# Two-layer transformer decoder with cross-attention, mixture-of-experts and quantised feed-forward

A Trainium2 kernel in Tile, and a series of changes to it. Each change is traced through the code, then its result is given.

The kernel runs two decoder layers over 2048 tokens, held as four groups of 512 in `self.x`, with the transposed copies in `self.xT`. TensorE does projections, scores and transposes into PSUM; `wide` tiles take two slots of two banks, `bank` tiles three slots and `acc` tiles one slot. VectorE and ScalarE move PSUM results to SBUF in turn through `evac`, and ScalarE applies the exponentials. In `l1_attn` queries and keys are split into a high and a low float32r part, and `ahead` computes row maxima some chunks before `weights` and `mix` use them. Semaphores and slot waits are generated from the tile accesses, so a slot is reused only after all accesses to the earlier tile have ended.

## The inputs

The reference program's inputs, by name, type and shape:

~~~text
x: float32 [2, 1024, 256]
ctx_1024: float32 [2, 64, 256]
mask_BxSxS2_bk1: bool [2, 1024, 64]
L0_attn_w_q: float32 [16, 256, 64]
L0_attn_w_k: float32 [16, 256, 64]
L0_attn_w_v: float32 [16, 256, 64]
L0_attn_w_o: float32 [1024, 256]
L0_xattn_W_kv: float32 [256, 512]
L0_xattn_b_kv: float32 [512]
L0_xattn_W_q: float32 [256, 256]
L0_xattn_b_q: float32 [256]
L0_xattn_W1: float32 [256, 1024]
L0_xattn_b1: float32 [1024]
L0_xattn_W2: float32 [1024, 256]
L0_xattn_b2: float32 [256]
L0_ffn_Wr: float32 [256, 8]
L0_ffn_br: float32 [8]
L0_ffn_W1: float32 [8, 256, 1024]
L0_ffn_b1: float32 [8, 1024]
L0_ffn_W2: float32 [8, 1024, 256]
L0_ffn_b2: float32 [8, 256]
L1_attn_W_qkv: float32 [256, 768]
L1_attn_b_qkv: float32 [768]
L1_attn_W_proj: float32 [256, 256]
L1_attn_b_proj: float32 [256]
L1_xattn_wq: float32 [256, 256]
L1_xattn_wk: float32 [256, 256]
L1_xattn_wv: float32 [256, 256]
L1_xattn_wo: float32 [256, 256]
L1_ffn_clip_x: float32 [1]
L1_ffn_clip_down: float32 [1]
L1_ffn_w_gate: float32 [704, 256]
L1_ffn_w_up: float32 [704, 256]
L1_ffn_w_down: float32 [256, 704]
~~~

## The kernel

This version passes the check below. Parts that the changes do not touch are left out, as marked.

~~~python
from contextlib import ExitStack
import concourse.bass as bass
import concourse.tile as tile
from concourse import mybir, bass_isa
from concourse.masks import make_identity
from concourse._compat import with_exitstack
F32 = mybir.dt.float32
BF16 = mybir.dt.bfloat16
U8 = mybir.dt.uint8
F32R = mybir.dt.float32r
I32 = mybir.dt.int32
AF = mybir.ActivationFunctionType
ALU = mybir.AluOpType
AX = mybir.AxisListType
P = 128
B, S, D = 2, 1024, 256
T = B * S
NG = 4
GT = T // NG
SK = 64
E = 8
EPS = 1e-5
QMAX = 127.0
MAGIC = 12582912.0
R_XK, R_XQ, R_XB1, R_MB1, R_LQ, R_LK = 0, 2, 4, 12, 76, 78
class Decoder:
    def __init__(self, ctx, tc, t):
        self.ctx, self.tc, self.nc, self.t = ctx, tc, tc.nc, t
        self.n_evac = 0
        pool = lambda name, bufs, **kw: ctx.enter_context(tc.tile_pool(name=name, bufs=bufs, **kw))
        self.const = pool("const", 1)
        self.wp = pool("weights", 4)
        self.xp = pool("x", 6)
        self.rp = pool("r", 4)
        self.sm = pool("small", 4)
        self.ps_s = pool("ps_s", 2, space=bass.MemoryType.PSUM)
        self.ps_t = pool("ps_t", 3, space=bass.MemoryType.PSUM)
        self.ps_a = pool("ps_a", 1, space=bass.MemoryType.PSUM)
    def wide(self):
        return self.ps_s.tile([P, 2, 512], F32, tag="s", name="wide")
    def bank(self):
        return self.ps_t.tile([P, 512], F32, tag="t", name="bank")
    def acc(self):
        return self.ps_a.tile([P, 512], F32, tag="a", name="acc")
    def evac(self, out, in_, scale=None):
        nc = self.nc
        self.n_evac += 1
        if self.n_evac % 2:
            if scale is None:
                nc.vector.tensor_copy(out, in_)
            else:
                nc.vector.tensor_scalar(out, in_, scale, None, ALU.mult)
        elif scale is None:
            nc.scalar.copy(out, in_)
        else:
            nc.scalar.activation(out, in_, AF.Copy, scale=scale)
    def weight(self, src, parts, cols):
        w = self.wp.tile([P, 2048], F32, tag="w", name="w")
        v = w[:, : parts * cols].rearrange("p (a c) -> p a c", a=parts)
        if src is not None:
            self.nc.sync.dma_start(v, src)
        return v
    def setup(self):
        nc, t, const = self.nc, self.t, self.const
        self.ident = const.tile([P, P], F32, name="ident")
        make_identity(nc, self.ident)
        self.identb = const.tile([P, P], BF16, name="identb")
        nc.vector.tensor_copy(self.identb, self.ident)
        self.nhalf = const.tile([P, 4], F32, name="nhalf")
        nc.gpsimd.memset(self.nhalf, -0.5)
        self.x = []
        for g in range(NG):
            xg = self.xp.tile([P, 4, D], F32, tag="x", name="xg")
# ... lines 74 to 76 left out
            )
            self.x.append(xg)
        rows = const.tile([P, P], F32, name="rows")
        nc.gpsimd.memset(rows, 0.0)
        q = nc.scalar
        q.dma_start(rows[R_XK : R_XK + 2, :], t["L0_xattn_b_kv"][0:D].rearrange("(r c) -> r c", c=P))
# ... lines 83 to 91 left out
        self.cols = const.tile([P, P], F32, name="cols")
        nc.vector.tensor_copy(self.cols, ps[:, 0:P])
        def row(name, src, n):
            r = const.tile([P, n], F32, name=name)
            q.dma_start(r, src.partition_broadcast(P))
            return r
# ... lines 98 to 102 left out
        self.clip = const.tile([P, 2], F32, name="clip")
        q.dma_start(self.clip[:, 0:1], t["L1_ffn_clip_x"].partition_broadcast(P))
        q.dma_start(self.clip[:, 1:2], t["L1_ffn_clip_down"].partition_broadcast(P))
        self.mb2 = const.tile([E, D], F32, name="mb2")
        q.dma_start(self.mb2, t["L0_ffn_b2"])
        ctxn = const.tile([P, D], F32, name="ctxn")
# ... lines 109 to 112 left out
        self.ctxT = const.tile([P, 2, P], F32, name="ctxT")
        nc.vector.tensor_copy(self.ctxT.rearrange("p a c -> p (a c)"), ps[:, 0 : 2 * P])
    def transposed(self, xg):
        nc = self.nc
        xT = self.xp.tile([P, 2, GT], F32, tag="xT", name="xT")
        for c in range(2):
            ps = self.bank()
            for i in range(4):
                nc.tensor.transpose(
                    ps[:, i * P : (i + 1) * P], xg[:, i, c * P : (c + 1) * P], self.ident
                )
            self.evac(xT[:, c, :], ps)
        return xT
    def layernorm(self, r):
        nc = self.nc
        mv = self.sm.tile([P, 4, 2], F32, tag="mv", name="mv")
        for i in range(4):
            st = self.sm.tile([P, 6], F32, tag="st", name="st")
            nc.vector.bn_stats(st, r[:, i, :])
            nc.vector.bn_aggr(mv[:, i, :], st)
        ve = self.sm.tile([P, 4], F32, tag="ve", name="ve")
        nc.vector.tensor_scalar(ve, mv[:, :, 1], EPS, None, ALU.add)
        rstd = self.sm.tile([P, 4], F32, tag="rstd", name="rstd")
        nc.gpsimd.tensor_tensor(rstd, ve, self.nhalf, ALU.pow)
        x = self.xp.tile([P, 4, D], F32, tag="x", name="xg")
        for i in range(4):
            nc.vector.tensor_scalar(
                x[:, i, :], r[:, i, :], mv[:, i, 0:1], rstd[:, i : i + 1], ALU.subtract, ALU.mult
            )
        return x
    def attention(self, b, pools, G, hp, wq, wk, wv, xT, scale, bq=None, bk=None, bv=None):
        nc = self.nc
        st = P // hp
        ptp, pp, qkp, vp, aop = pools
        aoT = aop.tile([P, G, S], F32, tag="aoT", name="aoT")
        units = []
        for g in range(G):
            for qb in range(4):
                for j in range(0, hp, 2):
                    units.append((g, qb, j))
        made = {}
        def project(g):
            cols = slice(g * P, (g + 1) * P)
            out = []
            for w, bias, by in ((wq, bq, scale), (wk, bk, None)):
                d = qkp.tile([P, S], F32, tag="qk", name="qk")
                ps = self.wide()
                for blk in range(2):
                    for c in range(2):
                        nc.tensor.matmul(
                            ps[:, blk, :], lhsT=w[:, c, cols], rhs=xT[2 * b + blk][:, c, :],
                            start=c == 0, stop=c == 1,
                        )
                flat = ps.rearrange("p a c -> p (a c)")
                if bias is None:
                    self.evac(d, flat, by)
                else:
                    nc.vector.tensor_scalar(
                        d, flat, self.cols[:, bias + g : bias + g + 1], by or 1.0, ALU.add, ALU.mult
                    )
                out.append(d)
            v = vp.tile([P, 8, P], F32, tag="v", name="v")
            ps = self.wide().rearrange("p a (k c) -> p (a k) c", c=P)
            for kt in range(8):
                for c in range(2):
                    nc.tensor.matmul(
                        ps[:, kt, :],
                        lhsT=xT[2 * b + kt // 4][:, c, (kt % 4) * P : (kt % 4 + 1) * P],
                        rhs=wv[:, c, cols], start=c == 0, stop=c == 1,
                    )
            if bv is None:
                self.evac(v, ps)
            else:
                nc.vector.tensor_tensor(
                    v, ps, bv[:, cols].unsqueeze(1).to_broadcast([P, 8, P]), ALU.add
                )
            return (*out, v)
        def softmax(unit, qt):
            g, qb, j = unit
            qT, kT, _ = made[g]
            q0 = qb * 256 + qt * P
            sc = [self.wide(), self.wide()]
            for kb in range(2):
# ... lines 196 to 202 left out
            for h in range(2):
                nm = self.sm.tile([P, 1], F32, tag="nm", name="nm")
                nc.vector.tensor_reduce(nm, sc[h], AX.XY, ALU.max, negate=True)
                p = pp.tile([P, S], F32, tag="p", name="p")
                sum_ = self.sm.tile([P, 1], F32, tag="sum", name="sum")
# ... lines 208 to 210 left out
                rs = self.sm.tile([P, 1], F32, tag="rs", name="rs")
# ... lines 212 to 214 left out
            return out
        def turn(p, pT, qt):
            for half in range(2):
                ps = self.bank()
                for k in range(4):
                    kt = half * 4 + k
                    nc.tensor.transpose(
                        ps[:, k * P : (k + 1) * P], p[:, kt * P : (kt + 1) * P], self.ident
                    )
                self.evac(
                    pT[:, half * 4 : half * 4 + 4, qt * P : (qt + 1) * P],
                    ps.rearrange("p (k q) -> p k q", q=P),
                )
        state = {}
        def finish(unit, qt, probs):
            g, qb, j = unit
            if qt == 0:
                state["pT"] = [ptp.tile([P, 8, 256], F32, tag="pT", name="pT") for _ in range(2)]
# ... lines 233 to 260 left out
    def projected(self, aT, wo, nchunk, i0):
        ps = self.acc().rearrange("p (i d) -> p i d", i=2)
        for i in range(2):
            for c in range(nchunk):
                self.nc.tensor.matmul(
                    ps[:, i, :], lhsT=aT[:, c, (i0 + i) * P : (i0 + i + 1) * P], rhs=wo[:, c, :],
                    start=c == 0, stop=c == nchunk - 1,
                )
        return ps
    def after_attention(self, b, aoT, wo, G, residual):
        for h in range(2):
            g = 2 * b + h
            r = self.rp.tile([P, 4, D], F32, tag="r", name="r")
            for i in range(0, 4, 2):
                ps = self.projected(aoT, wo, G, h * 4 + i)
                residual(g, i, r[:, i : i + 2, :], ps)
            self.x[g] = self.layernorm(r)
    def attention_pools(self, s):
        return [
            s.enter_context(self.tc.tile_pool(name=n, bufs=k))
            for n, k in (("pT", 3), ("p", 3), ("qk", 4), ("v", 2), ("aoT", 1))
        ]
# ... lines 283 to 295 left out
        def residual(g, i, r, ps):
            nc.vector.scalar_tensor_tensor(
                r.rearrange("p i d -> p (i d)"),
                self.x[g][:, i : i + 2, :].rearrange("p i d -> p (i d)"), 2.0,
                ps.rearrange("p i d -> p (i d)"), ALU.mult, ALU.add,
            )
# ... lines 302 to 310 left out
    def l0_xattn(self):
# ... lines 312 to 316 left out
        with ExitStack() as s:
            one = s.enter_context(self.tc.tile_pool(name="xa1", bufs=1))
            two = s.enter_context(self.tc.tile_pool(name="xa2", bufs=2))
            kT = one.tile([P, 2, P], F32, name="xkT")
            v = one.tile([SK, B, D], F32, name="xv")
# ... lines 322 to 345 left out
            for g in range(NG):
                b = g // 2
                xT = self.xT[g]
                xb = self.rp.tile([P, 4, D], F32, tag="r", name="r")
# ... lines 350 to 352 left out
                qT = two.tile([P, 2, GT], F32, name="xqT")
# ... lines 354 to 372 left out
                nm = self.sm.tile([P, 4], F32, tag="nm4", name="nm4")
                nc.vector.tensor_reduce(nm, sc, AX.X, ALU.max, negate=True)
                p = two.tile(wide4, F32, name="xp")
                nc.vector.tensor_tensor(p, sc, nm.unsqueeze(2).to_broadcast(wide4), ALU.add)
                nc.scalar.activation(p, p, AF.Exp)
                sum_ = self.sm.tile([P, 4], F32, tag="sum4", name="sum4")
                nc.vector.tensor_reduce(sum_, p, AX.X, ALU.add)
                rs = self.sm.tile([P, 4], F32, tag="rs4", name="rs4")
# ... lines 381 to 385 left out
                pT = two.tile([SK, GT], F32, name="xpT")
                self.evac(pT, ps[0:SK, :])
                ps = self.wide()
                for m in range(2):
                    nc.tensor.matmul(
                        ps[:, m, :], lhsT=v[:, b, m * P : (m + 1) * P], rhs=pT, start=True, stop=True
                    )
                oT = two.tile([P, 2, GT], F32, name="xoT")
                self.evac(oT, ps)
                hT = two.tile([P, 8, GT], F32, name="xhT")
                for f in range(0, 8, 2):
# ... lines 397 to 403 left out
                    for k in range(2):
                        nc.scalar.activation(
                            hT[:, f + k, :], ps[:, k, :], AF.Gelu,
                            bias=self.cols[:, R_XB1 + f + k : R_XB1 + f + k + 1],
                        )
                for i in range(0, 4, 2):
                    ps = self.projected(hT, w2, 8, i)
                    nc.vector.tensor_tensor(xb[:, i : i + 2, :], ps, xb[:, i : i + 2, :], ALU.add)
                self.x[g] = self.layernorm(xb)
                nxT.append(self.transposed(self.x[g]))
            self.xT = nxT
    def entmax(self, pool):
        nc, t = self.nc, self.t
        NT = T // P
        full = [P, NT, E]
        wr = pool.tile([P, 2, E], F32, name="wr")
        nc.sync.dma_start(wr, t["L0_ffn_Wr"].rearrange("(c p) e -> p c e", p=P))
        ps = self.acc()[:, 0 : NT * E].rearrange("p (n e) -> p n e", e=E)
        for n in range(NT):
            for c in range(2):
# ... lines 424 to 427 left out
        xs = pool.tile(full, F32, name="xs")
        nc.vector.tensor_tensor(xs, ps, self.br.unsqueeze(1).to_broadcast(full), ALU.add)
        nc.vector.tensor_scalar(xs, xs, 0.5, None, ALU.mult)
        small = lambda name: pool.tile([P, NT], F32, name=name)
        mx, lo, dm, tau, f_lo, sum_, pr = map(small, ("mx", "lo", "dm", "tau", "flo", "esum", "pr"))
        u = pool.tile(full, F32, name="u")
        p = pool.tile(full, F32, name="gates")
        def power(at):
            nc.vector.tensor_tensor(u, xs, at.unsqueeze(2).to_broadcast(full), ALU.subtract)
            nc.vector.scalar_tensor_tensor(p, u, 0.0, u, ALU.max, ALU.mult)
            nc.vector.tensor_reduce(sum_, p, AX.X, ALU.add)
        nc.vector.tensor_reduce(mx, xs, AX.X, ALU.max)
        nc.vector.tensor_scalar(lo, mx, -1.0, None, ALU.add)
        nc.vector.tensor_scalar(dm, mx, -((1.0 / E) ** 0.5), None, ALU.add)
        nc.vector.tensor_tensor(dm, dm, lo, ALU.subtract)
        power(lo)
        nc.vector.tensor_scalar(f_lo, sum_, -1.0, None, ALU.add)
        for _ in range(25):
            nc.vector.tensor_scalar(dm, dm, 0.5, None, ALU.mult)
            nc.vector.tensor_tensor(tau, lo, dm, ALU.add)
            power(tau)
# ... lines 449 to 455 left out
    def l0_ffn(self):
        nc, t = self.nc, self.t
        with ExitStack() as s:
            one = s.enter_context(self.tc.tile_pool(name="moe1", bufs=1))
            two = s.enter_context(self.tc.tile_pool(name="moe2", bufs=3))
            gates = self.entmax(one)
            accs = []
            def begin():
                gT = one.tile([E, T], F32, name="gT")
# ... lines 465 to 471 left out
                for g in range(NG):
                    a = self.rp.tile([P, 4, D], F32, tag="r", name="r")
                    for i in range(0, 4, 2):
                        ps = self.acc().rearrange("p (i d) -> p i d", i=2)
                        for k in range(2):
                            n = g * 4 + i + k
# ... lines 478 to 483 left out
                        )
                    accs.append(a)
            def hidden(e, g, w1):
                hT = two.tile([P, 8, GT], F32, name="mhT")
                for f in range(0, 8, 2):
# ... lines 489 to 495 left out
                    for k in range(2):
                        col = R_MB1 + e * 8 + f + k
                        bias = self.cols[:, col : col + 1]
                        if f == 0 and k == 0:
                            nc.vector.tensor_scalar(
                                hT[:, f + k, :], ps[:, k, :], bias, 0.0, ALU.add, ALU.max
                            )
                        else:
                            nc.scalar.activation(hT[:, f + k, :], ps[:, k, :], AF.Relu, bias=bias)
                return hT
            def gather(e, g, hT, w2):
                if not accs:
                    begin()
                for i in range(0, 4, 2):
                    ps = self.projected(hT, w2, 8, i)
                    for k in range(2):
                        a = accs[g][:, i + k, :]
                        nc.vector.scalar_tensor_tensor(
                            a, ps[:, k, :], gates[:, g * 4 + i + k, e : e + 1], a, ALU.mult, ALU.add
                        )
            last = None
            for e in range(E):
                w1 = self.weight(t["L0_ffn_W1"][e].rearrange("(c p) f -> p c f", p=P), 2, 4 * D)
                w2 = self.weight(t["L0_ffn_W2"][e].rearrange("(f p) d -> p f d", p=P), 8, D)
                for g in range(NG):
                    hT = hidden(e, g, w1)
                    if last is not None:
                        gather(*last)
                    last = (e, g, hT, w2)
# ... lines 525 to 528 left out
    def l1_attn(self):
# ... lines 530 to 532 left out
        with ExitStack() as s:
            pool = lambda n, k: s.enter_context(self.tc.tile_pool(name=n, bufs=k))
            one, qkp, stp, ptp, rawp = pool("la1", 1), pool("qk", 1), pool("st", 2), pool("pT", 8), pool("raw", 2)
            eye = one.tile([P, 32], F32, name="eye32")
            nc.vector.tensor_reduce(
# ... lines 538 to 540 left out
            for name, at in (("qh", (0, 2)), ("ql", (1, 3)), ("kh", (0, 1)), ("kl", (2, 3))):
                f = one.tile([P, P], F32, name=f"sel_{name}")
                nc.gpsimd.memset(f, 0.0)
                for k in at:
                    nc.gpsimd.tensor_copy(
                        f.rearrange("p (a k i) -> p a k i", a=2, k=4)[:, :, k, :],
                        eye.rearrange("p (a i) -> p a i", a=2),
                    )
                sel[name] = one.tile([P, P], F32R, name=f"selr_{name}")
                nc.vector.tensor_copy(sel[name], f)
            ones = one.tile([P, P], F32R, name="onesr")
            f = one.tile([P, P], F32, name="onesf")
            nc.gpsimd.memset(f, 1.0)
            nc.vector.tensor_copy(ones, f)
            cz = []
            for k in range(2):
                z = one.tile([P, 4, 2, 64], F32, name=f"cz{k}")
                nc.gpsimd.memset(z, 0.0)
                cz.append(z)
            def project(b, m):
                parts = {}
                for name, lo, bias in (("q", 0, R_LQ), ("k", D, R_LK)):
                    ps = self.wide()
                    for blk in range(2):
                        for c in range(2):
                            nc.tensor.matmul(
                                ps[:, blk, :], lhsT=w[:, c, lo + m * P : lo + (m + 1) * P],
                                rhs=self.xT[2 * b + blk][:, c, :], start=c == 0, stop=c == 1,
                            )
                    flat = ps.rearrange("p a c -> p (a c)")
                    col = self.cols[:, bias + m : bias + m + 1]
                    both = self.wp.tile([P, 2 * S], F32, tag="w", name="w")
                    x, top = both[:, :S], both[:, S:].bitcast(I32)
                    nc.scalar.activation(x, flat, AF.Identity, bias=col)
                    nc.vector.tensor_scalar(top, x.bitcast(I32), -4096, None, ALU.bitwise_and)
                    hi = qkp.tile([P, S], F32R, name=f"{name}h")
                    nc.scalar.copy(hi, top.bitcast(F32))
                    rest = qkp.tile([P, S], F32R, name=f"{name}l")
                    nc.gpsimd.tensor_tensor(rest, x, top.bitcast(F32), ALU.subtract)
                    parts[name + "h"], parts[name + "l"] = hi, rest
                return parts
            def values(b):
                v = qkp.tile([P, 8, 288], F32, name="v")
                nc.gpsimd.memset(v, 1.0)
                heads = v[:, :, 0:272].rearrange("p k (h i) -> p k h i", i=17)
                for k in range(0, 8, 4):
                    ps = self.wide()
                    for kt in range(k, k + 4):
                        o = ps.rearrange("p a (i c) -> p (a i) c", c=D)[:, kt - k, :]
                        for c in range(2):
                            nc.tensor.matmul(
                                o, lhsT=self.xT[2 * b + kt // 4][:, c, (kt % 4) * P : (kt % 4 + 1) * P],
                                rhs=w[:, c, 2 * D : 3 * D], start=c == 0, stop=c == 1,
                            )
                    for kt in range(k, k + 4):
                        o = ps.rearrange("p a (i c) -> p (a i) c", c=D)[:, kt - k, :]
                        nc.vector.tensor_tensor(
                            heads[:, kt, :, 0:16], o.rearrange("p (h i) -> p h i", i=16),
                            self.lbv.rearrange("p (h i) -> p h i", i=16), ALU.add,
                        )
                return v
            def stacks(parts, jp):
                j = jp % 4
                rows = slice(32 * j, 32 * j + 32)
                out = []
                for name in ("q", "k"):
                    ps = self.wide()
                    for blk in range(2):
                        for k, half in enumerate("hl"):
                            nc.tensor.matmul(
                                ps[:, blk, :], lhsT=sel[name + half][rows, :],
                                rhs=parts[name + half][rows, blk * 512 : (blk + 1) * 512],
                                start=k == 0, stop=k == 1,
                            )
                    st = stp.tile([P, S], F32R, tag=name, name=f"{name}st", bufs=3)
                    self.evac(st, ps.rearrange("p a c -> p (a c)"))
                    out.append(st)
                return out
            state = {}
            def maxima(qk, qb, qt):
                qst, kst = qk
                if qt == 0:
                    state["nm"] = self.sm.tile([P, 4, 2], F32, tag="nm8", name="nm8")
                q0 = qb * 512 + qt * P
                sc = [self.wide(), self.wide()]
                for kb in range(2):
                    for a in range(2):
                        rows = slice(64 * a, 64 * a + 64)
                        nc.tensor.matmul(
                            sc[a][:, kb, :], lhsT=qst[rows, q0 : q0 + P],
                            rhs=kst[rows, kb * 512 : (kb + 1) * 512], start=True, stop=True,
                        )
                for a in range(2):
                    nc.vector.tensor_reduce(
                        state["nm"][:, qt, a : a + 1], sc[a], AX.XY, ALU.max, negate=True
                    )
            def shifts(n):
                nm, z = state["nm"], cz[n % 2]
                hi = self.sm.tile([P, 4, 2], F32R, tag="nmh", name="nmh")
                nc.vector.tensor_copy(hi, nm)
                nc.vector.tensor_copy(z[:, :, :, 0], hi.bitcast(F32))
                nc.vector.tensor_tensor(z[:, :, :, 1], nm, hi.bitcast(F32), ALU.subtract)
                ps = self.bank()
                for qt in range(4):
# ... lines 645 to 647 left out
                c = stp.tile([P, 512], F32R, tag="c", name="c")
                self.evac(c, ps)
                return c
            def weights(qk, qb, c, kt, pT):
                qst, kst = qk
                ps = [self.bank(), self.bank()]
                for a in range(2):
                    rows = slice(64 * a, 64 * a + 64)
                    nc.tensor.matmul(
                        ps[a], lhsT=kst[rows, kt * P : (kt + 1) * P],
                        rhs=qst[rows, qb * 512 : (qb + 1) * 512], start=True, stop=False,
                    )
                for a in range(2):
                    rows = slice(64 * a, 64 * a + 64)
                    nc.tensor.matmul(ps[a], lhsT=ones[rows, :], rhs=c[rows, :], start=False, stop=True)
                for a in range(2):
                    nc.scalar.activation(pT[a], ps[a], AF.Exp, scale=0.25)
            def mix(v, jp, kt, pT, av):
                for a in range(2):
                    h = 2 * jp + a
                    o = 32 * (h % 4)
                    nc.tensor.matmul(
                        av[o : o + 32, :], lhsT=v[:, kt, 17 * h : 17 * h + 32], rhs=pT[a],
                        start=kt == 0, stop=kt == 7, tile_position=(0, o),
                    )
            def quotient(av, a_tok, quad):
                raw = rawp.tile([P, 512], F32, tag="raw", name="raw")
                self.evac(raw, av)
                ps = self.bank().rearrange("p (t h i) -> p t h i", t=4, h=4)
                for qt in range(4):
                    nc.tensor.transpose(
                        ps[:, qt].rearrange("p h i -> p (h i)"), raw[:, qt * P : (qt + 1) * P], self.ident
                    )
                rz = self.sm.tile([P, 4, 4], F32, tag="rz", name="rz")
                nc.vector.reciprocal(rz, ps[:, :, :, 16])
                nc.vector.tensor_tensor(
                    a_tok[:, :, quad, :].rearrange("p t (h i) -> p t h i", i=16), ps[:, :, :, 0:16],
                    rz.unsqueeze(3).to_broadcast([P, 4, 4, 16]), ALU.mult,
                )
            nxT = [None] * NG
            def output(b, qb, a_tok):
                g = 2 * b + qb
                aT = rawp.tile([P, 2, GT], F32, tag="aT", name="aT")
                for c in range(2):
                    ps = self.bank()
                    for i in range(4):
                        nc.tensor.transpose(
                            ps[:, i * P : (i + 1) * P],
                            a_tok[:, i, 2 * c : 2 * c + 2, :].rearrange("p a i -> p (a i)"), self.ident,
                        )
                    self.evac(aT[:, c, :], ps)
                r = self.rp.tile([P, 4, D], F32, tag="r", name="r")
                for i in range(0, 4, 2):
                    ps = self.projected(aT, wo, 2, i)
                    rv = r[:, i : i + 2, :]
                    nc.gpsimd.tensor_tensor(
                        rv, self.x[g][:, i : i + 2, :], self.lbp.unsqueeze(1).to_broadcast([P, 2, D]), ALU.add
                    )
                    nc.vector.tensor_tensor(rv, ps, rv, ALU.add)
                self.x[g] = self.layernorm(r)
                nxT[g] = self.transposed(self.x[g])
            for b in range(B):
                parts, v = project(b, 0), values(b)
                a_tok = [rawp.tile([P, 4, 4, 64], F32, tag="a_tok", name="a_tok") for _ in range(2)]
                steps = [(2 * quad + k, qb) for quad in range(4) for qb in range(2) for k in range(2)]
                qk = {0: stacks(parts, 0)}
                chunks = [(jp, qb, qt) for jp, qb in steps for qt in range(4)]
                at = 0
                def ahead(upto):
                    nonlocal at, parts
                    while at < min(upto, len(chunks)):
                        jp, qb, qt = chunks[at]
                        if jp not in qk:
                            if jp == 4:
                                parts = project(b, 1)
                            qk[jp] = stacks(parts, jp)
                        maxima(qk[jp], qb, qt)
                        at += 1
                        if qt == 3:
                            made[jp, qb] = shifts(at // 4)
                made = {}
                ahead(6)
                late = []
                for n, (jp, qb) in enumerate(steps):
                    if jp % 2 == 0:
                        av = self.acc()
                    for kt in range(8):
                        pT = [ptp.tile([P, 512], F32, tag="pT", name="pT") for _ in range(2)]
                        weights(qk[jp], qb, made[jp, qb], kt, pT)
                        if kt % 2 == 0:
                            ahead(4 * n + 7 + kt // 2)
                        late.append((v, jp, kt, pT, av))
                        if len(late) > 2:
                            mix(*late.pop(0))
                    while late:
                        mix(*late.pop(0))
                    if jp % 2 == 1:
                        quotient(av, a_tok[qb], jp // 2)
                for qb in range(2):
                    output(b, qb, a_tok[qb])
            self.xT = nxT
    def l1_xattn(self):
        nc, t = self.nc, self.t
        H = 16
        with ExitStack() as s:
            one = s.enter_context(self.tc.tile_pool(name="lx1", bufs=1))
            two = s.enter_context(self.tc.tile_pool(name="lx2", bufs=2))
            mask = one.tile([P, T // P, SK], U8, name="mask")
# ... lines 756 to 758 left out
            keep = one.tile([P, T // P, SK], U8, name="keep")
            nc.vector.tensor_scalar(keep, mask, 0.0, None, ALU.is_equal)
            wT = []
            for name in ("wq", "wk", "wv", "wo"):
                w = two.tile([P, 2, D], F32, name="lxw")
# ... lines 764 to 771 left out
                v = one.tile([P, 2, D], F32, name=f"lx{name}T")
                self.evac(v.rearrange("p a c -> p (a c)"), ps)
                wT.append(v)
            wqT, wkT, wvT, woT = wT
            ofhead = one.tile([P, 8], F32, name="ofhead")
# ... lines 777 to 786 left out
            kT = one.tile([P, 2, P], F32, name="lxkT")
            self.evac(kT.rearrange("p a c -> p (a c)"), ps[:, 0 : 2 * P])
            kblk = one.tile([P, B, 2, 8, SK], F32, name="kblk")
# ... lines 790 to 797 left out
            twice = one.tile([P, 2, B, 2, SK], F32, name="twice")
# ... lines 799 to 810 left out
            vblk = one.tile([P, B, H, 16], F32, name="vblk")
            nc.gpsimd.memset(vblk, 0.0)
            for k in range(2):
                rows = slice(k * SK, (k + 1) * SK)
# ... lines 815 to 820 left out
            for g in range(NG):
                b = g // 2
                xT = self.xT[g]
                qT = two.tile([P, 2, GT], F32, name="lxqT")
# ... lines 825 to 832 left out
                pT = two.tile([P, 8, GT], F32, name="lxpT")
                for i in range(4):
                    p = two.tile(wide, F32, name="lxp", bufs=3)
                    nc.gpsimd.memset(p, -1e10)
                    ps = self.wide()
                    for m in range(2):
# ... lines 839 to 846 left out
                    nm = self.sm.tile([P, H], F32, tag="nmh", name="nmh")
# ... lines 848 to 850 left out
                    sum_ = self.sm.tile([P, H], F32, tag="sumh", name="sumh")
                    nc.vector.tensor_reduce(sum_, p, AX.X, ALU.add)
                    rs = self.sm.tile([P, H], F32, tag="rsh", name="rsh")
                    nc.vector.reciprocal(rs, sum_)
                    nc.gpsimd.tensor_tensor(p, p, rs.unsqueeze(2).to_broadcast(wide), ALU.mult)
                    for half in range(2):
                        tp = self.bank()
# ... lines 858 to 863 left out
                        self.evac(
                            pT[:, half * 4 : half * 4 + 4, i * P : (i + 1) * P],
                            tp.rearrange("p (k q) -> p k q", q=P),
                        )
                aoT = two.tile([P, 2, GT], F32, name="lxaoT")
                for c in range(2):
                    av = self.acc()
                    for k in range(4):
                        m = c * 4 + k
                        nc.tensor.matmul(
                            av[32 * k : 32 * k + 32, :],
                            lhsT=vblk[:, b, 2 * m : 2 * m + 2, :].rearrange("p h i -> p (h i)"),
                            rhs=pT[:, m, :], start=True, stop=True,
                        )
                    self.evac(aoT[:, c, :], av)
                r = self.rp.tile([P, 4, D], F32, tag="r", name="r")
                for i in range(0, 4, 2):
# ... lines 881 to 885 left out
    def rounded(self, out, v, by, tail):
        nc = self.nc
        nc.vector.tensor_scalar(v, v, by, QMAX, ALU.mult, ALU.min)
        nc.vector.tensor_scalar(v, v, -QMAX - 1.0, MAGIC, ALU.max, ALU.add)
        tail.tensor_scalar(out, v, -MAGIC, 1.0, ALU.add, ALU.mult)
    def l1_ffn(self, out):
        nc, t = self.nc, self.t
        I = 704
        NI = 6
        last = I - 5 * P
        with ExitStack() as s:
            one = s.enter_context(self.tc.tile_pool(name="lf1", bufs=1))
            prep = s.enter_context(ExitStack())
            two = prep.enter_context(self.tc.tile_pool(name="lf2", bufs=2))
            sig = one.tile([P, 2], F32, name="sig")
            nc.scalar.activation(sig, self.clip, AF.Sigmoid)
            def scales(w, n):
                sc = one.tile([P, 2, n], F32, name=f"sc{len(made)}")
                nc.vector.tensor_reduce(sc[:, 0, :], w, AX.X, ALU.max, apply_absolute_value=True)
                nc.vector.tensor_scalar(sc[:, 0, :], sc[:, 0, :], 1.0 / QMAX, None, ALU.mult)
                nc.vector.reciprocal(sc[:, 1, :], sc[:, 0, :])
                return sc[:, 0, :], sc[:, 1, :]
            made = []
            for name in ("w_gate", "w_up"):
                w = two.tile([P, NI, D], F32, name="fw")
                nc.gpsimd.memset(w[:, NI - 1, :], 1.0)
                src = t["L1_ffn_" + name]
                nc.sync.dma_start(w[:, 0:5, :], src[0 : 5 * P, :].rearrange("(c p) d -> p c d", p=P))
                nc.sync.dma_start(w[0:last, 5, :], src[5 * P : I, :])
                sc, rc = scales(w, NI)
                wq = two.tile([P, NI, D], BF16, name="fwq")
                for c in range(NI):
                    self.rounded(wq[:, c, :], w[:, c, :], rc[:, c : c + 1], nc.vector)
                wT = one.tile([P, 2, NI * P], BF16, name=f"{name}T")
                for d in range(2):
                    ps = self.ps_t.tile([P, 1024], BF16, tag="t", name="bankb")
# ... lines 922 to 925 left out
                    self.evac(wT[:, d, :], ps[:, 0 : NI * P])
                made.append((wT, sc))
            (wgT, sg), (wuT, su) = made
            w = two.tile([P, 2, I], F32, name="fwd")
            nc.sync.dma_start(w, t["L1_ffn_w_down"].rearrange("(c p) i -> p c i", p=P))
            sd, rc = scales(w, 2)
            wq = two.tile([P, 2, I], BF16, name="fwdq")
            for c in range(2):
                self.rounded(wq[:, c, :], w[:, c, :], rc[:, c : c + 1], nc.vector)
            wdT = one.tile([P, NI, D], BF16, name="wdT")
            for c in range(NI):
                n = P if c < NI - 1 else last
                ps = self.ps_t.tile([P, 1024], BF16, tag="t", name="bankb")
# ... lines 939 to 943 left out
            ones = one.tile([P, P], F32, name="ones")
            nc.gpsimd.memset(ones, 1.0)
            ps = self.bank()
            for d in range(2):
                dg = two.tile([P, P], F32, name="dg")
# ... lines 949 to 952 left out
            srow = one.tile([P, D], F32, name="srow")
            self.evac(srow, ps[:, 0:D])
            prep.close()
            def whole_scale(parts, k, name):
                sc = one.tile([P, 4], F32, name=name)
                nc.vector.tensor_reduce(sc[:, 0:1], parts, AX.X, ALU.max)
                nc.gpsimd.partition_all_reduce(sc[:, 1:2], sc[:, 0:1], P, bass_isa.ReduceOp.max)
                nc.vector.tensor_scalar(
                    sc[:, 2:3], sc[:, 1:2], sig[:, k : k + 1], 1.0 / QMAX, ALU.mult, ALU.mult
                )
                nc.vector.reciprocal(sc[:, 3:4], sc[:, 2:3])
                return sc[:, 2:3], sc[:, 3:4]
            xm = one.tile([P, NG], F32, name="xm")
# ... lines 966 to 972 left out
            big = s.enter_context(self.tc.tile_pool(name="lf3", bufs=1))
            two = s.enter_context(self.tc.tile_pool(name="lf4", bufs=2))
            h = big.tile([P, NI, T], F32, name="h")
            hm = one.tile([P, NI * NG], F32, name="hm")
            nc.gpsimd.memset(hm, 0.0)
            for g in range(NG):
                v = two.tile([P, 4, D], F32, name="xv")
                nc.vector.tensor_scalar(v, self.x[g], rx, QMAX, ALU.mult, ALU.min)
                nc.vector.tensor_scalar(v, v, -QMAX - 1.0, MAGIC, ALU.max, ALU.add)
                xq = two.tile([P, 4, D], BF16, name="xq")
                nc.gpsimd.tensor_scalar(xq, v, -MAGIC, 1.0, ALU.add, ALU.mult)
                xqT = two.tile([P, 2, GT], BF16, name="xqT")
                for c in range(2):
                    ps = self.ps_t.tile([P, 1024], BF16, tag="t", name="bankb")
# ... lines 987 to 991 left out
                for c in range(NI):
# ... lines 993 to 1000 left out
                    sl = two.tile([P, GT], F32, name="sl")
# ... lines 1002 to 1014 left out
            for g in range(NG):
                hq = two.tile([P, NI, GT], BF16, name="hq")
# ... lines 1017 to 1021 left out
                r = self.rp.tile([P, 4, D], F32, tag="r", name="r")
# ... lines 1023 to 1037 left out
    def store(self, out, g, x):
        b, h = divmod(g, 2)
        self.nc.sync.dma_start(
            out[b, h * GT : (h + 1) * GT, :].rearrange("(i p) d -> p i d", p=P), x
        )
@with_exitstack
def kernel_body(ctx: ExitStack, tc: tile.TileContext, t, out):
    d = Decoder(ctx, tc, t)
    d.setup()
    d.l0_attn()
    d.l0_xattn()
    d.l0_ffn()
    d.l1_attn()
    d.l1_xattn()
    d.l1_ffn(out)
_INS = [
# ... lines 1054 to 1062 left out
def kernel(**inputs):
# ... lines 1064 to 1068 left out
    for name in _INS:
        a = np.ascontiguousarray(inputs[name])
        arrays[f"in_{name}"] = a
        t[name] = nc.dram_tensor(
            f"in_{name}", a.shape, mybir.dt.from_np(a.dtype), kind="ExternalInput"
        ).ap()
    out = nc.dram_tensor("out_0", (B, S, D), F32, kind="ExternalOutput").ap()
# ... lines 1076 to 1080 left out
~~~

## The check

Each version is built for the chip and then run in the instruction-level simulator with its race detector on. The run must end, and the outputs must be finite and agree with the reference within bounds. A version can fail by a data race (a PSUM bank conflict among them), a semaphore race, a deadlock, NaN or inf, wrong values, a read of memory that it has not written, or a refusal by the build. The simulator fills memory that was never written with NaN and refuses most reads of bytes that still belong to an earlier tile. Tile gives a tile its slot at its first write; tiles of one tag take their slots in the order in which the code first writes them, while other ready work may be reordered; a deadlock over slots is found when the kernel is built.

## Change 1, to the kernel above

~~~diff
--- before.py
+++ after.py
@@ -8,7 +8,6 @@
 BF16 = mybir.dt.bfloat16
 U8 = mybir.dt.uint8
 F32R = mybir.dt.float32r
-I32 = mybir.dt.int32
 AF = mybir.ActivationFunctionType
 ALU = mybir.AluOpType
 AX = mybir.AxisListType
@@ -569,14 +568,12 @@
                             )
                     flat = ps.rearrange("p a c -> p (a c)")
                     col = self.cols[:, bias + m : bias + m + 1]
-                    both = self.wp.tile([P, 2 * S], F32, tag="w", name="w")
-                    x, top = both[:, :S], both[:, S:].bitcast(I32)
-                    nc.scalar.activation(x, flat, AF.Identity, bias=col)
-                    nc.vector.tensor_scalar(top, x.bitcast(I32), -4096, None, ALU.bitwise_and)
                     hi = qkp.tile([P, S], F32R, name=f"{name}h")
-                    nc.scalar.copy(hi, top.bitcast(F32))
+                    nc.scalar.activation(hi, flat, AF.Identity, bias=col)
                     rest = qkp.tile([P, S], F32R, name=f"{name}l")
-                    nc.gpsimd.tensor_tensor(rest, x, top.bitcast(F32), ALU.subtract)
+                    nc.vector.scalar_tensor_tensor(
+                        rest, flat, col, hi.bitcast(F32), ALU.add, ALU.subtract
+                    )
                     parts[name + "h"], parts[name + "l"] = hi, rest
                 return parts
             def values(b):
~~~

The change has ScalarE write `hi` straight from PSUM with the bias, and VectorE form `rest` from PSUM, the bias and `hi`, dropping the integer mask and its scratch tile. Two things are to be checked: whether `hi` as stored is a value the float32r matmul takes exactly, with `rest` holding the remainder, and whether the `wide` tile behind `flat` keeps its slot until both engines have read it.

ScalarE reads `flat`, adds `col` and writes `hi`, a tile of dtype `F32R`. The DMA page of the Trainium skill says, of DMAs, that a float32r source is read as float32 and a float32r destination always casts. If an engine's write casts in the same way, `hi` is stored in the matmul's format and `hi.bitcast(F32)` gives its value. The passing kernel already rests on that property in `shifts`, which splits `nm` with `nc.vector.tensor_copy(hi, nm)`. VectorE forms flat + col - `hi` from those stored bytes, so what the cast removed lands in `rest`, less what the cast of `rest` itself removes. The `sel` tiles hold only 0 and 1, and each head's four groups of 16 rows pair every query part with every key part.

The `wide` tile has two readers. `rest` also reads `hi`, so VectorE starts after ScalarE's instruction has completed, and the two never read those banks together. The slot is released only after both accesses. `flat` is the only PSUM tensor input of `scalar_tensor_tensor`, within the limit of one on the skill's PSUM page. The q and k passes take one `wide` each, and a pass that waits for the single `qkp` slot of `hi` or `rest` waits only for `stacks` matmuls and `project` accesses written earlier in the code.

Verdict: it passes the check.

Result: the version passed the check.

## Change 2, to the kernel above

~~~diff
--- before.py
+++ after.py
@@ -612,7 +612,7 @@
                                 rhs=parts[name + half][rows, blk * 512 : (blk + 1) * 512],
                                 start=k == 0, stop=k == 1,
                             )
-                    st = stp.tile([P, S], F32R, tag=name, name=f"{name}st", bufs=3)
+                    st = stp.tile([P, S], F32R, tag=name, name=f"{name}st")
                     self.evac(st, ps.rearrange("p a c -> p (a c)"))
                     out.append(st)
                 return out
~~~

The change drops `bufs=3` from the `st` tiles in `stacks`, so tags `q` and `k` take the two slots of `stp`. Two things are to be checked: whether the last `weights` reads of the pair that must free a slot can run without waiting for the `stacks` call that needs it, and whether `wide` tiles held by a waiting `evac` are not needed by those reads.

`steps` runs (0, 0), (1, 0), (0, 1), (1, 1), (2, 0), so pair 2 begins at chunk 16. `ahead(4 * n + 7 + kt // 2)` reaches 17 at n = 2, kt = 4, and there `stacks` asks for a third tile of tags `q` and `k`. Pair 0 holds the older slot. Its maxima, chunks 0 to 3 and 8 to 11, are done, but `weights` still reads it at kt 5, 6 and 7 of step 2, later in the code. Those calls read pair 0's stacks, `ones` and `made[0, 1]`, all already written, and nothing from pair 2. Being ready, they run while the new `evac` waits. Every later pair of the same `b` meets the slot of pair `jp - 2` at the same kt, and the next `b` starts after this one's last `weights` in the code.

The waiting `evac` calls can hold both `wide` slots, one for q and one for k. `weights` takes its two score tiles from `bank`, its exponentials write `pT`, and `mix` writes the `av` tile already held. The next `bank` in `shifts` is written in step 3, after those of kt 5 to 7. The reads finish, pair 0's slots free and `stacks` proceeds.

Verdict: it passes the check.

Result: the version passed the check.

## Change 3, on top of change 1

~~~diff
--- before.py
+++ after.py
@@ -609,7 +609,7 @@
                                 rhs=parts[name + half][rows, blk * 512 : (blk + 1) * 512],
                                 start=k == 0, stop=k == 1,
                             )
-                    st = stp.tile([P, S], F32R, tag=name, name=f"{name}st", bufs=3)
+                    st = stp.tile([P, S], F32R, tag=name, name=f"{name}st")
                     self.evac(st, ps.rearrange("p a c -> p (a c)"))
                     out.append(st)
                 return out
@@ -706,7 +706,8 @@
             for b in range(B):
                 parts, v = project(b, 0), values(b)
                 a_tok = [rawp.tile([P, 4, 4, 64], F32, tag="a_tok", name="a_tok") for _ in range(2)]
-                steps = [(2 * quad + k, qb) for quad in range(4) for qb in range(2) for k in range(2)]
+                av = [None, None]
+                steps = [(jp, qb) for jp in range(8) for qb in range(2)]
                 qk = {0: stacks(parts, 0)}
                 chunks = [(jp, qb, qt) for jp, qb in steps for qt in range(4)]
                 at = 0
@@ -727,19 +728,19 @@
                 late = []
                 for n, (jp, qb) in enumerate(steps):
                     if jp % 2 == 0:
-                        av = self.acc()
+                        av[qb] = self.acc()
                     for kt in range(8):
                         pT = [ptp.tile([P, 512], F32, tag="pT", name="pT") for _ in range(2)]
                         weights(qk[jp], qb, made[jp, qb], kt, pT)
                         if kt % 2 == 0:
                             ahead(4 * n + 7 + kt // 2)
-                        late.append((v, jp, kt, pT, av))
+                        late.append((v, jp, kt, pT, av[qb]))
                         if len(late) > 2:
                             mix(*late.pop(0))
                     while late:
                         mix(*late.pop(0))
                     if jp % 2 == 1:
-                        quotient(av, a_tok[qb], jp // 2)
+                        quotient(av[qb], a_tok[qb], jp // 2)
                 for qb in range(2):
                     output(b, qb, a_tok[qb])
             self.xT = nxT
~~~

The change runs each `jp` for both `qb` before the next, keeps one `av` accumulator per `qb`, and gives the `st` tiles two slots per tag. Two things are to be checked: whether two slots of tags `q` and `k` cover the pairs that `ahead` and `weights` use in this order, and whether `ps_a` has a slot for each `av` tile that is live between its first `mix` and its `quotient`.

Chunk 16 is the first of pair 2 in the new order, and `ahead(4 * n + 7 + kt // 2)` reaches it at n = 2, kt = 4. The last `weights` on pair 0 is kt 7 of step 1, earlier in the code. Two slots per tag cover pairs 1 and 2, provided step 1 can end.

`pool("ps_a", 1, ...)` gives tag `a` one slot. Step 0, (0, 0), takes it for `av[0]`, which `quotient` reads only at the end of step 2, (1, 0). Step 1, (0, 1), must write `av[1]` with its first `mix`, and that waits for the slot. Step 1's exponentials write two `pT` tiles per kt, so kt 0 to 3 fill all 8 slots, and only the waiting mixes free them. The tiles of step 2 come later in tag `pT`, so its mixes into `av[0]` never get operands and `quotient(av[qb], a_tok[qb], jp // 2)` never runs.

So `av[1]` waits for `av[0]`, `av[0]` for `pT`, and `pT` for `av[1]`. Step 1's `weights` stall too, and pair 0 keeps its `st` slots from pair 2.

Verdict: it deadlocks.

Result: the version deadlocked.

~~~text
DeadlockException: Deadlock detected!
Tile v_14140 (needed by I-14141, InstMemset from kernel.py::581) is waiting for a slot of tag 'v' (without tag= or offset=, a tile's tag is its name) of pool 'qk' (bufs=1); all of that tag's slots are held by v_11508.
Tile acc_11768 (needed by I-11826, InstMatmult from kernel.py::666) is waiting for a slot of tag 'a' of pool 'ps_a' (bufs=1); all of that tag's slots are held by acc_11613.
Tile pT_11840 (needed by I-11848, InstActivation from kernel.py::661) is waiting for a slot of tag 'pT' (without tag= or offset=, a tile's tag is its name) of pool 'pT' (bufs=8); all of that tag's slots are held by pT_11769, pT_11770, pT_11787, pT_11788, pT_11797, pT_11798, pT_11828, pT_11829.
[cut]
~~~
